# A change to a kernel

A Trainium2 kernel in Tile for eight cores. Each change is traced through the code before it is run; then its result is given, and at the end why.

## The inputs

From the reference program:

~~~python
kernel_name = 'mk_flamingo_gated_d1_seqx_r4_a30753'
~~~

The reference program's inputs, by name, type and shape, before any split over the cores:

~~~text
x: bfloat16 [32, 256, 256]
ctx_1024: bfloat16 [32, 256, 256]
g_xattn: bfloat16 [1]
g_ffn: bfloat16 [1]
L0_xattn_Wq: bfloat16 [256, 1024]
L0_xattn_Wkv: bfloat16 [256, 2048]
L0_xattn_Wout: bfloat16 [1024, 256]
L0_xattn_bout: bfloat16 [256]
L0_ffn_ln1_g: bfloat16 [256]
L0_ffn_ln1_b: bfloat16 [256]
L0_ffn_w1: bfloat16 [1024, 256]
L0_ffn_b1: bfloat16 [1024]
L0_ffn_ln2_g: bfloat16 [1024]
L0_ffn_ln2_b: bfloat16 [1024]
L0_ffn_w2: bfloat16 [256, 1024]
L0_ffn_b2: bfloat16 [256]
~~~

## The kernel

This version passes the check below.

~~~python
import ml_dtypes
import numpy as np
from concourse import mybir
F32 = mybir.dt.float32
BF16 = mybir.dt.bfloat16
FP16 = mybir.dt.float16
AF = mybir.ActivationFunctionType
OP = mybir.AluOpType
AX = mybir.AxisListType
ET = mybir.EngineType
P = 128
D = 256
H = 1024
NT = 8
G = 2
NG = NT // G
MAGIC = 1536.0
LN_EPS = 1e-5
FLOOR = 1e-5
def input_shard_spec():
    cores = ("core_a", "core_b", "hbm")
    return {"x": (cores, None, None), "ctx_1024": (cores, None, None)}
def kernel(tc, ins, outs):
    nc = tc.nc
    out = outs[0]
    ident_bf = nc.inline_tensor(np.eye(P, dtype=ml_dtypes.bfloat16), name="ident_bf")
    ident_hf = nc.inline_tensor(np.eye(P, dtype=np.float16), name="ident_hf")
    x_v = ins["x"][:, :, :].rearrange("b s d -> (b s) d").rearrange("(p j) d -> p j d", p=P)
    c_v = ins["ctx_1024"][:, :, :].rearrange("b s d -> (b s) d").rearrange("(p j) d -> p j d", p=P)
    out_v = (
        out[:, :, :]
        .rearrange("b s d -> (b s) d")
        .rearrange("(r p j) d -> p r (j d)", r=8, p=P)
    )
    with (
        tc.sbuf_pool(name="const", bufs=1) as const,
        tc.sbuf_pool(name="work", bufs=3) as work,
        tc.sbuf_pool(name="xst", bufs=4) as xst,
        tc.sbuf_pool(name="small", bufs=6) as small,
        tc.psum_pool(name="psU", bufs=2) as psU,
        tc.psum_pool(name="psY", bufs=1) as psY,
        tc.psum_pool(name="psX", bufs=1) as psX,
        tc.psum_pool(name="psQ", bufs=1) as psQ,
        tc.psum_pool(name="psO", bufs=1) as psO,
    ):
        idb = const.tile([P, P], BF16, name="idb")
        idh = const.tile([P, P], FP16, name="idh")
        wv = const.tile([P, 2, H], BF16, name="wv")
        wo = const.tile([P, 8, D], BF16, name="wo")
        w1 = const.tile([P, 8 * D], BF16, name="w1")
        w2 = const.tile([P, 2 * H], BF16, name="w2")
        xs = [const.tile([P, G * D], BF16, name=f"xs{g}") for g in range(NG)]
        cs = [const.tile([P, G * D], BF16, name=f"cs{g}") for g in range(NG)]
        b1row = const.tile([1, H], BF16, name="b1row")
        borow = const.tile([1, D], BF16, name="borow")
        bog = const.tile([1, G * D], BF16, name="bog")
        ones1 = const.tile([1, P], BF16, name="ones1")
        onesf = const.tile([P, P], F32, name="onesf")
        b2b = const.tile([P, D], BF16, name="b2b")
        g1b = const.tile([P, G * D], BF16, name="g1b")
        l1b = const.tile([P, G * D], BF16, name="l1b")
        g2b = const.tile([P, H], BF16, name="g2b")
        l2b = const.tile([P, H], BF16, name="l2b")
        gates = const.tile([P, 2], BF16, name="gates")
        def bcast(k):
            return ins[k][:].partition_broadcast(P)
        def half(v, g):
            return v[:, g * G : (g + 1) * G, :].rearrange("p j d -> p (j d)")
        nc.scalar.preload_act_table(AF.Gelu)
        nc.sync.dma_start(idb[:], ident_bf[:])
        nc.scalar.dma_start(gates[:, 0:1], bcast("g_xattn"))
        nc.sync.dma_start(wv[:], ins["L0_xattn_Wkv"][:, H : 2 * H].rearrange("(k p) f -> p k f", p=P))
        nc.scalar.dma_start(wo[:], ins["L0_xattn_Wout"][:, :].rearrange("(k p) f -> p k f", p=P))
        nc.sync.dma_start(cs[0][:], half(c_v, 0))
        nc.sync.dma_start(xs[0][:], half(x_v, 0))
        nc.gpsimd.dma_start(borow[:], ins["L0_xattn_bout"][:].partition_broadcast(1))
        nc.gpsimd.dma_start(idh[:], ident_hf[:])
        nc.sync.dma_start(w1[:].rearrange("p (k f) -> p k f", k=8), ins["L0_ffn_w1"][:, :].rearrange("(k p) f -> p k f", p=P))
        for i in range(G):
            nc.gpsimd.dma_start(g1b[:, i * D : (i + 1) * D], bcast("L0_ffn_ln1_g"))
            nc.gpsimd.dma_start(l1b[:, i * D : (i + 1) * D], bcast("L0_ffn_ln1_b"))
        nc.gpsimd.dma_start(b1row[:], ins["L0_ffn_b1"][:].partition_broadcast(1))
        nc.sync.dma_start(cs[1][:], half(c_v, 1))
        nc.sync.dma_start(xs[1][:], half(x_v, 1))
        nc.gpsimd.dma_start(gates[:, 1:2], bcast("g_ffn"))
        nc.gpsimd.dma_start(b2b[:], bcast("L0_ffn_b2"))
        nc.gpsimd.dma_start(g2b[:], bcast("L0_ffn_ln2_g"))
        nc.gpsimd.dma_start(l2b[:], bcast("L0_ffn_ln2_b"))
        nc.sync.dma_start(w2[:].rearrange("p (k f) -> p k f", k=2), ins["L0_ffn_w2"][:, :].rearrange("(k p) f -> p k f", p=P))
        for g in range(2, NG):
            nc.sync.dma_start(cs[g][:], half(c_v, g))
            nc.sync.dma_start(xs[g][:], half(x_v, g))
        nc.vector.memset(ones1[:], 1.0)
        nc.vector.memset(onesf[:], 1.0)
        mhalf = const.tile([P, G], F32, name="mhalf")
        nc.vector.memset(mhalf[:], -0.5)
        tgx = const.tile([P, 1], F32, name="tgx")
        nc.scalar.activation(tgx[:], gates[:, 0:1], AF.Tanh)
        wvT = const.tile([P, 8, D], BF16, name="wvT")
        for h in range(2):
            pt = (psX if h == 0 else psQ).tile([P, 4, D], BF16, tag="T")
            for i in range(4):
                for c in range(2):
                    n = h * 4 + i
                    nc.tensor.transpose(pt[:, i, c * P : (c + 1) * P], wv[:, c, n * P : (n + 1) * P], idb[:])
            nc.vector.tensor_copy(wvT[:, h * 4 : h * 4 + 4, :], pt[:])
        M = const.tile([P, 2, D], BF16, name="M")
        for c in range(2):
            pm = psO.tile([P, D], F32, tag="O")
            for n in range(8):
                nc.tensor.matmul(pm[:], wvT[:, n, c * P : (c + 1) * P], wo[:, n, :], start=(n == 0), stop=(n == 7))
            nc.scalar.activation(M[:, c, :], pm[:], AF.Copy, scale=tgx[:])
        for i in range(G):
            nc.scalar.activation(bog[:, i * D : (i + 1) * D], borow[:], AF.Copy, scale=tgx[0:1, :])
        def absmean(w, name):
            scr = work.tile([P, 2048], BF16, tag="wscr")
            tot = const.tile([P, 1], F32, name=name + "tot")
            nc.scalar.activation(scr[:], w[:], AF.Abs, accum_out=tot[:])
            ps = psO.tile([P, 1], F32, tag="O")
            nc.tensor.matmul(ps[:], onesf[:], tot[:], start=True, stop=True)
            mean = const.tile([P, 1], F32, name=name + "mean")
            nc.vector.tensor_scalar(mean[:], ps[:], 1.0 / (D * H), FLOOR, OP.mult, OP.max)
            inv = const.tile([P, 1], F32, name=name + "inv")
            nc.vector.reciprocal(inv[:], mean[:])
            return mean, inv
        def ternary(eng, w, inv, name):
            q = const.tile([P, 2048], FP16, name=name + "q")
            eng.tensor_scalar(q[:], w[:], inv[:], MAGIC, OP.mult, OP.add)
            q2 = const.tile([P, 2048], FP16, name=name + "q2")
            eng.tensor_scalar(q2[:], q[:], MAGIC + 1.0, MAGIC - 1.0, OP.min, OP.max)
            return q2
        xT = {}
        xbs = {}
        us = {}
        def xstage(g):
            pct = psX.tile([P, G, 2, P], BF16, tag="T")
            for i in range(G):
                for c in range(2):
                    nc.tensor.transpose(pct[:, i, c, :], cs[g][:, i * D + c * P : i * D + (c + 1) * P], idb[:])
            ctT = xst.tile([P, G, 2, P], BF16, tag="ctT")
            nc.scalar.copy(ctT[:], pct[:])
            py = psY.tile([P, G * D], F32, tag="Y")
            for i in range(G):
                sl = slice(i * D, (i + 1) * D)
                nc.tensor.matmul(py[:, sl], idb[:], xs[g][:, sl], start=True, stop=False)
                nc.tensor.matmul(py[:, sl], ones1[:], bog[:, sl], start=False, stop=False)
                for c in range(2):
                    nc.tensor.matmul(py[:, sl], ctT[:, i, c, :], M[:, c, :], start=False, stop=(c == 1))
            st = small.tile([P, G, 6], F32, tag="st")
            mv = small.tile([P, G, 2], F32, tag="mv")
            for i in range(G):
                nc.vector.bn_stats(st[:, i, :], py[:, i * D : (i + 1) * D])
            for i in range(G):
                nc.vector.bn_aggr(mv[:, i, :], st[:, i, :])
            vv = small.tile([P, G], F32, tag="vv")
            nc.vector.tensor_scalar(vv[:], mv[:, :, 1], 1.0 + LN_EPS, LN_EPS * LN_EPS, OP.mult, OP.add)
            rr = small.tile([P, G], F32, tag="rr")
            nc.gpsimd.tensor_tensor(rr[:], vv[:], mhalf[:], OP.pow)
            xb = xst.tile([P, G * D], F32, tag="xb")
            nc.vector.tensor_tensor(xb[:], py[:], b2g[:], OP.add)
            nmr = small.tile([P, G], F32, tag="nmr")
            nc.vector.scalar_tensor_tensor(nmr[:], mv[:, :, 0], -1.0, rr[:], OP.mult, OP.mult)
            z = xst.tile([P, G * D], BF16, tag="z")
            for i in range(G):
                sl = slice(i * D, (i + 1) * D)
                nc.scalar.activation(z[:, sl], py[:, sl], AF.Identity, bias=nmr[:, i : i + 1], scale=rr[:, i : i + 1])
            z2 = xst.tile([P, G * D], BF16, tag="z2")
            h1 = xst.tile([P, G, D], BF16, tag="h1")
            nc.vector.tensor_tensor(z2[:], z[:], g1b[:], OP.mult)
            nc.vector.tensor_tensor(h1[:].rearrange("p a b -> p (a b)"), z2[:], l1b[:], OP.add)
            am = small.tile([P, G], F32, tag="am")
            nc.vector.tensor_reduce(am[:], h1[:], AX.X, OP.max, apply_absolute_value=True)
            amc = small.tile([P, G], F32, tag="amc")
            nc.vector.tensor_scalar(amc[:], am[:], FLOOR, 1.0 / 127.0, OP.max, OP.mult)
            s1 = small.tile([P, G], F32, tag="s1")
            nc.vector.reciprocal(s1[:], amc[:])
            stp = small.tile([P, G], F32, tag="stp")
            nc.vector.tensor_scalar(stp[:], amc[:], mw1[:], None, OP.mult)
            q1 = xst.tile([P, G, D], FP16, tag="q1")
            hd = xst.tile([P, G, D], BF16, tag="hd")
            for i in range(G):
                nc.gpsimd.tensor_scalar(q1[:, i, :], h1[:, i, :], s1[:, i : i + 1], MAGIC, OP.mult, OP.add)
                nc.gpsimd.tensor_scalar(hd[:, i, :], q1[:, i, :], -MAGIC, stp[:, i : i + 1], OP.add, OP.mult)
            pht = psX.tile([P, G, 2, P], BF16, tag="T")
            for i in range(G):
                for c in range(2):
                    nc.tensor.transpose(pht[:, i, c, :], hd[:, i, c * P : (c + 1) * P], idb[:])
            hT = xst.tile([P, G, 2, P], BF16, tag="hT")
            nc.scalar.copy(hT[:], pht[:])
            xT[g] = hT
            xbs[g] = xb
        def main_a(j):
            g, i = divmod(j, G)
            hT = xT[g]
            pu = psU.tile([P, H], F32, tag="U")
            for f in range(2):
                sl = slice(f * 512, (f + 1) * 512)
                nc.tensor.matmul(pu[:, sl], ones1[:], b1row[:, sl], start=True, stop=False)
                for c in range(2):
                    nc.tensor.matmul(pu[:, sl], hT[:, i, c, :], w1T[:, c, sl], start=False, stop=(c == 1))
            u = work.tile([P, H], BF16, tag="u")
            su = small.tile([P, 2], F32, tag="su")
            nc.scalar.activation(u[:], pu[:], AF.Gelu, accum_out=su[:, 0:1])
            scr = work.tile([P, H], BF16, tag="scr")
            nc.scalar.activation(scr[:], u[:], AF.Square, scale=1.0 / 32.0, accum_out=su[:, 1:2])
            nm2 = small.tile([P, 1], F32, tag="nm2")
            nc.vector.scalar_tensor_tensor(nm2[:], su[:, 0:1], -1.0 / (H * H), su[:, 0:1], OP.mult, OP.mult)
            var = small.tile([P, 1], F32, tag="var")
            nc.vector.tensor_scalar(var[:], nm2[:], su[:, 1:2], 0.0, OP.add, OP.max)
            vae = small.tile([P, 1], F32, tag="vae")
            nc.vector.tensor_scalar(vae[:], var[:], LN_EPS, None, OP.add)
            r2 = small.tile([P, 1], F32, tag="r2")
            nc.gpsimd.tensor_tensor(r2[:], vae[:], mhalf[:, 0:1], OP.pow)
            me = small.tile([P, 1], F32, tag="me")
            nc.vector.tensor_scalar(me[:], su[:, 0:1], 1.0 / H, None, OP.mult)
            t = work.tile([P, H], BF16, tag="t")
            nc.vector.tensor_scalar(t[:], u[:], me[:], r2[:], OP.subtract, OP.mult)
            a = work.tile([P, H], BF16, tag="a")
            nc.gpsimd.tensor_tensor(a[:], t[:], g2b[:], OP.mult)
            c2 = work.tile([P, H], BF16, tag="c2")
            nc.vector.tensor_tensor(c2[:], a[:], l2b[:], OP.add)
            am2 = small.tile([P, 1], F32, tag="am2")
            nc.vector.tensor_reduce(am2[:], c2[:], AX.X, OP.max, apply_absolute_value=True)
            ac2 = small.tile([P, 1], F32, tag="ac2")
            nc.vector.tensor_scalar(ac2[:], am2[:], FLOOR, 1.0 / 127.0, OP.max, OP.mult)
            s2 = small.tile([P, 1], F32, tag="s2")
            nc.vector.reciprocal(s2[:], ac2[:])
            dq = small.tile([P, 1], F32, tag="dq")
            nc.gpsimd.tensor_scalar(dq[:], ac2[:], sc2[:], 1.0, OP.mult, OP.mult)
            q2 = work.tile([P, H], FP16, tag="q2")
            nc.vector.tensor_scalar(q2[:], c2[:], s2[:], MAGIC, OP.mult, OP.add)
            us[j] = (q2, dq)
        def main_b(j):
            g, i = divmod(j, G)
            q2, dq = us.pop(j)
            pq = psQ.tile([P, H], FP16, tag="T")
            for n in range(8):
                nc.tensor.transpose(pq[:, n * P : (n + 1) * P], q2[:, n * P : (n + 1) * P], idh[:])
            qT = work.tile([P, H], BF16, tag="qT")
            nc.scalar.activation(qT[:], pq[:], AF.Copy, bias=-MAGIC)
            po = psO.tile([P, D], F32, tag="O")
            for n in range(8):
                nc.tensor.matmul(po[:], qT[:, n * P : (n + 1) * P], w2T[:, n, :], start=(n == 0), stop=(n == 7))
            nc.vector.scalar_tensor_tensor(mine[j][:], po[:], dq[:], xbs[g][:, i * D : (i + 1) * D], OP.mult, OP.add)
        mine = [const.tile([P, D], BF16, name=f"mine{j}") for j in range(NT)]
        every = [const.tile([P, 8, D], BF16, name=f"every{j}") for j in range(NT)]
        with tc.collective(
            replica_groups=[list(range(8))], shared_outs=[e[:] for e in every], sems=NT
        ) as cc:
            mw1, inv1 = absmean(w1, "w1")
            w1q = ternary(nc.vector, w1, inv1, "w1")
            w1T = const.tile([P, 2, H], BF16, name="w1T")
            for c in range(2):
                pt = psQ.tile([P, H], FP16, tag="T")
                for n in range(8):
                    nc.tensor.transpose(pt[:, n * P : (n + 1) * P], w1q[:, n * D + c * P : n * D + (c + 1) * P], idh[:])
                nc.vector.tensor_scalar(w1T[:, c, :], pt[:], -MAGIC, None, OP.add)
            tgf = const.tile([P, 1], F32, name="tgf")
            nc.scalar.activation(tgf[:], gates[:, 1:2], AF.Tanh)
            b2g = const.tile([P, G * D], F32, name="b2g")
            for i in range(G):
                nc.gpsimd.tensor_scalar(b2g[:, i * D : (i + 1) * D], b2b[:], tgf[:], 1.0, OP.mult, OP.mult)
            xstage(0)
            xstage(1)
            mw2, inv2 = absmean(w2, "w2")
            w2q = ternary(nc.gpsimd, w2, inv2, "w2")
            w2T = const.tile([P, 8, D], BF16, name="w2T")
            for h in range(2):
                pt = psQ.tile([P, 4, D], FP16, tag="T")
                for i in range(4):
                    for c in range(2):
                        n = h * 4 + i
                        nc.tensor.transpose(pt[:, i, c * P : (c + 1) * P], w2q[:, c * H + n * P : c * H + (n + 1) * P], idh[:])
                nc.scalar.activation(w2T[:, h * 4 : h * 4 + 4, :], pt[:], AF.Copy, bias=-MAGIC)
            sc2 = const.tile([P, 1], F32, name="sc2")
            nc.vector.tensor_scalar(sc2[:], mw2[:], tgf[:], None, OP.mult)
            main_a(0)
            main_a(1)
            xstage(2)
            main_a(2)
            main_b(0)
            main_a(3)
            main_b(1)
            xstage(3)
            main_a(4)
            main_b(2)
            main_a(5)
            main_b(3)
            main_a(6)
            main_b(4)
            main_a(7)
            main_b(5)
            main_b(6)
            main_b(7)
            for j in range(NT):
                inc = cc.remote_dma_broadcast_einops(
                    every[j][:], mine[j][:], remote_sem=cc.sems[j], repeat="R p f -> S p R f"
                )
            for j in range(NT):
                cc.wait_inc(cc.sems[j], inc, acquire=[every[j][:]])
                nc.sync.dma_start(out_v[:, :, j * D : (j + 1) * D], every[j][:])
~~~

## The check

Each version is built for the chip and then run in the instruction-level simulator with its race detector on. The run must end, and the outputs must be finite and agree with the reference within bounds. A version can fail by a data race, a semaphore race, a deadlock, NaN or inf, wrong values, a read of memory that it has not written, or a refusal by the build. The simulator fills memory that was never written with NaN and refuses most reads of bytes that still belong to an earlier tile. Tile gives a tile its slot at its first write; tiles of one tag take their slots in the order in which the code first writes them, while other ready work may be reordered; a deadlock over slots is found when the kernel is built.

## Change 1, to the kernel above

~~~diff
--- before.py
+++ after.py
@@ -73,20 +73,20 @@
         nc.scalar.dma_start(wo[:], ins["L0_xattn_Wout"][:, :].rearrange("(k p) f -> p k f", p=P))
         nc.sync.dma_start(cs[0][:], half(c_v, 0))
         nc.sync.dma_start(xs[0][:], half(x_v, 0))
+        nc.scalar.dma_start(w1[:].rearrange("p (k f) -> p k f", k=8), ins["L0_ffn_w1"][:, :].rearrange("(k p) f -> p k f", p=P))
         nc.gpsimd.dma_start(borow[:], ins["L0_xattn_bout"][:].partition_broadcast(1))
         nc.gpsimd.dma_start(idh[:], ident_hf[:])
-        nc.sync.dma_start(w1[:].rearrange("p (k f) -> p k f", k=8), ins["L0_ffn_w1"][:, :].rearrange("(k p) f -> p k f", p=P))
         for i in range(G):
             nc.gpsimd.dma_start(g1b[:, i * D : (i + 1) * D], bcast("L0_ffn_ln1_g"))
             nc.gpsimd.dma_start(l1b[:, i * D : (i + 1) * D], bcast("L0_ffn_ln1_b"))
+        nc.gpsimd.dma_start(gates[:, 1:2], bcast("g_ffn"))
+        nc.gpsimd.dma_start(b2b[:], bcast("L0_ffn_b2"))
         nc.gpsimd.dma_start(b1row[:], ins["L0_ffn_b1"][:].partition_broadcast(1))
         nc.sync.dma_start(cs[1][:], half(c_v, 1))
         nc.sync.dma_start(xs[1][:], half(x_v, 1))
-        nc.gpsimd.dma_start(gates[:, 1:2], bcast("g_ffn"))
-        nc.gpsimd.dma_start(b2b[:], bcast("L0_ffn_b2"))
+        nc.sync.dma_start(w2[:].rearrange("p (k f) -> p k f", k=2), ins["L0_ffn_w2"][:, :].rearrange("(k p) f -> p k f", p=P))
         nc.gpsimd.dma_start(g2b[:], bcast("L0_ffn_ln2_g"))
         nc.gpsimd.dma_start(l2b[:], bcast("L0_ffn_ln2_b"))
-        nc.sync.dma_start(w2[:].rearrange("p (k f) -> p k f", k=2), ins["L0_ffn_w2"][:, :].rearrange("(k p) f -> p k f", p=P))
         for g in range(2, NG):
             nc.sync.dma_start(cs[g][:], half(c_v, g))
             nc.sync.dma_start(xs[g][:], half(x_v, g))
@@ -94,45 +94,77 @@
         nc.vector.memset(onesf[:], 1.0)
         mhalf = const.tile([P, G], F32, name="mhalf")
         nc.vector.memset(mhalf[:], -0.5)
+        epst = const.tile([P, 1], F32, name="epst")
+        nc.vector.memset(epst[:], LN_EPS)
         tgx = const.tile([P, 1], F32, name="tgx")
-        nc.scalar.activation(tgx[:], gates[:, 0:1], AF.Tanh)
+        tgf = const.tile([P, 1], F32, name="tgf")
+        b2g = const.tile([P, G * D], F32, name="b2g")
         wvT = const.tile([P, 8, D], BF16, name="wvT")
-        for h in range(2):
-            pt = (psX if h == 0 else psQ).tile([P, 4, D], BF16, tag="T")
-            for i in range(4):
-                for c in range(2):
-                    n = h * 4 + i
-                    nc.tensor.transpose(pt[:, i, c * P : (c + 1) * P], wv[:, c, n * P : (n + 1) * P], idb[:])
-            nc.vector.tensor_copy(wvT[:, h * 4 : h * 4 + 4, :], pt[:])
         M = const.tile([P, 2, D], BF16, name="M")
-        for c in range(2):
-            pm = psO.tile([P, D], F32, tag="O")
-            for n in range(8):
-                nc.tensor.matmul(pm[:], wvT[:, n, c * P : (c + 1) * P], wo[:, n, :], start=(n == 0), stop=(n == 7))
-            nc.scalar.activation(M[:, c, :], pm[:], AF.Copy, scale=tgx[:])
-        for i in range(G):
-            nc.scalar.activation(bog[:, i * D : (i + 1) * D], borow[:], AF.Copy, scale=tgx[0:1, :])
-        def absmean(w, name):
-            scr = work.tile([P, 2048], BF16, tag="wscr")
-            tot = const.tile([P, 1], F32, name=name + "tot")
-            nc.scalar.activation(scr[:], w[:], AF.Abs, accum_out=tot[:])
+        w1T = const.tile([P, 2, H], BF16, name="w1T")
+        w2T = const.tile([P, 8, D], BF16, name="w2T")
+        sc2 = const.tile([P, 1], F32, name="sc2")
+        def fold_m():
+            nc.scalar.activation(tgx[:], gates[:, 0:1], AF.Tanh)
+            for h in range(2):
+                pt = (psX if h == 0 else psQ).tile([P, 4, D], BF16, tag="T")
+                for i in range(4):
+                    for c in range(2):
+                        n = h * 4 + i
+                        nc.tensor.transpose(pt[:, i, c * P : (c + 1) * P], wv[:, c, n * P : (n + 1) * P], idb[:])
+                nc.vector.tensor_copy(wvT[:, h * 4 : h * 4 + 4, :], pt[:])
+            for i in range(G):
+                nc.scalar.activation(bog[:, i * D : (i + 1) * D], borow[:], AF.Copy, scale=tgx[0:1, :])
+            for c in range(2):
+                pm = (psO if c == 0 else psY).tile([P, D], F32, tag="O" if c == 0 else "Y")
+                for n in range(8):
+                    nc.tensor.matmul(pm[:], wvT[:, n, c * P : (c + 1) * P], wo[:, n, :], start=(n == 0), stop=(n == 7))
+                nc.scalar.activation(M[:, c, :], pm[:], AF.Copy, scale=tgx[:])
+        def ternary(w, name, dst, dst_eng):
+            tot = const.tile([P, 2], F32, name=name + "tot")
+            scr = work.tile([P, H], BF16, tag="scr")
+            nc.scalar.activation(scr[:], w[:, 0:H], AF.Abs, accum_out=tot[:, 0:1])
+            nc.vector.tensor_reduce(tot[:, 1:2], w[:, H:], AX.X, OP.add, apply_absolute_value=True)
             ps = psO.tile([P, 1], F32, tag="O")
-            nc.tensor.matmul(ps[:], onesf[:], tot[:], start=True, stop=True)
+            nc.tensor.matmul(ps[:], onesf[:], tot[:, 0:1], start=True, stop=False)
+            nc.tensor.matmul(ps[:], onesf[:], tot[:, 1:2], start=False, stop=True)
             mean = const.tile([P, 1], F32, name=name + "mean")
             nc.vector.tensor_scalar(mean[:], ps[:], 1.0 / (D * H), FLOOR, OP.mult, OP.max)
             inv = const.tile([P, 1], F32, name=name + "inv")
             nc.vector.reciprocal(inv[:], mean[:])
-            return mean, inv
-        def ternary(eng, w, inv, name):
             q = const.tile([P, 2048], FP16, name=name + "q")
-            eng.tensor_scalar(q[:], w[:], inv[:], MAGIC, OP.mult, OP.add)
             q2 = const.tile([P, 2048], FP16, name=name + "q2")
-            eng.tensor_scalar(q2[:], q[:], MAGIC + 1.0, MAGIC - 1.0, OP.min, OP.max)
-            return q2
-        xT = {}
-        xbs = {}
-        us = {}
-        def xstage(g):
+            for f in range(2):
+                sl = slice(f * H, (f + 1) * H)
+                nc.vector.tensor_scalar(q[:, sl], w[:, sl], inv[:], MAGIC, OP.mult, OP.add)
+                nc.vector.tensor_scalar(q2[:, sl], q[:, sl], MAGIC + 1.0, MAGIC - 1.0, OP.min, OP.max)
+            return q2, mean
+        def w1_prep():
+            w1q, mean = ternary(w1, "w1", None, None)
+            pts = [(psQ if c == 0 else psX).tile([P, H], FP16, tag="T", name=f"w1p{c}") for c in range(2)]
+            for n in range(8):
+                for c in range(2):
+                    nc.tensor.transpose(pts[c][:, n * P : (n + 1) * P], w1q[:, n * D + c * P : n * D + (c + 1) * P], idh[:])
+            nc.vector.tensor_scalar(w1T[:, 0, :], pts[0][:], -MAGIC, None, OP.add)
+            nc.scalar.activation(w1T[:, 1, :], pts[1][:], AF.Copy, bias=-MAGIC)
+            return mean
+        def w2_prep_a():
+            w2q, mean = ternary(w2, "w2", None, None)
+            nc.vector.tensor_scalar(sc2[:], mean[:], tgf[:], None, OP.mult)
+            return w2q
+        def w2_prep_b(w2q):
+            for h in range(2):
+                pt = psQ.tile([P, 4, D], FP16, tag="T")
+                for i in range(4):
+                    for c in range(2):
+                        n = h * 4 + i
+                        nc.tensor.transpose(pt[:, i, c * P : (c + 1) * P], w2q[:, c * H + n * P : c * H + (n + 1) * P], idh[:])
+                if h == 0:
+                    nc.scalar.activation(w2T[:, 0:4, :], pt[:], AF.Copy, bias=-MAGIC)
+                else:
+                    nc.vector.tensor_scalar(w2T[:, 4:8, :], pt[:], -MAGIC, None, OP.add)
+        xS = {}
+        def x_pe(g):
             pct = psX.tile([P, G, 2, P], BF16, tag="T")
             for i in range(G):
                 for c in range(2):
@@ -146,6 +178,9 @@
                 nc.tensor.matmul(py[:, sl], ones1[:], bog[:, sl], start=False, stop=False)
                 for c in range(2):
                     nc.tensor.matmul(py[:, sl], ctT[:, i, c, :], M[:, c, :], start=False, stop=(c == 1))
+            xS[g] = py
+        def x_early(g):
+            py = xS[g]
             st = small.tile([P, G, 6], F32, tag="st")
             mv = small.tile([P, G, 2], F32, tag="mv")
             for i in range(G):
@@ -164,6 +199,9 @@
             for i in range(G):
                 sl = slice(i * D, (i + 1) * D)
                 nc.scalar.activation(z[:, sl], py[:, sl], AF.Identity, bias=nmr[:, i : i + 1], scale=rr[:, i : i + 1])
+            xS[g] = (z, xb)
+        def x_late(g, eng):
+            z, xb = xS[g]
             z2 = xst.tile([P, G * D], BF16, tag="z2")
             h1 = xst.tile([P, G, D], BF16, tag="h1")
             nc.vector.tensor_tensor(z2[:], z[:], g1b[:], OP.mult)
@@ -179,48 +217,67 @@
             q1 = xst.tile([P, G, D], FP16, tag="q1")
             hd = xst.tile([P, G, D], BF16, tag="hd")
             for i in range(G):
-                nc.gpsimd.tensor_scalar(q1[:, i, :], h1[:, i, :], s1[:, i : i + 1], MAGIC, OP.mult, OP.add)
-                nc.gpsimd.tensor_scalar(hd[:, i, :], q1[:, i, :], -MAGIC, stp[:, i : i + 1], OP.add, OP.mult)
+                eng.tensor_scalar(q1[:, i, :], h1[:, i, :], s1[:, i : i + 1], MAGIC, OP.mult, OP.add)
+                eng.tensor_scalar(hd[:, i, :], q1[:, i, :], -MAGIC, stp[:, i : i + 1], OP.add, OP.mult)
+            xS[g] = (hd, xb)
+        def x_tr(g):
+            hd, xb = xS[g]
             pht = psX.tile([P, G, 2, P], BF16, tag="T")
             for i in range(G):
                 for c in range(2):
                     nc.tensor.transpose(pht[:, i, c, :], hd[:, i, c * P : (c + 1) * P], idb[:])
             hT = xst.tile([P, G, 2, P], BF16, tag="hT")
             nc.scalar.copy(hT[:], pht[:])
-            xT[g] = hT
-            xbs[g] = xb
-        def main_a(j):
+            xS[g] = (hT, xb)
+        S = {}
+        def mm1(j):
+            if j >= NT:
+                return
             g, i = divmod(j, G)
-            hT = xT[g]
+            hT = xS[g][0]
             pu = psU.tile([P, H], F32, tag="U")
             for f in range(2):
                 sl = slice(f * 512, (f + 1) * 512)
                 nc.tensor.matmul(pu[:, sl], ones1[:], b1row[:, sl], start=True, stop=False)
                 for c in range(2):
                     nc.tensor.matmul(pu[:, sl], hT[:, i, c, :], w1T[:, c, sl], start=False, stop=(c == 1))
+            S[j] = pu
+        def gelu(j):
+            pu = S[j]
             u = work.tile([P, H], BF16, tag="u")
             su = small.tile([P, 2], F32, tag="su")
             nc.scalar.activation(u[:], pu[:], AF.Gelu, accum_out=su[:, 0:1])
             scr = work.tile([P, H], BF16, tag="scr")
             nc.scalar.activation(scr[:], u[:], AF.Square, scale=1.0 / 32.0, accum_out=su[:, 1:2])
-            nm2 = small.tile([P, 1], F32, tag="nm2")
-            nc.vector.scalar_tensor_tensor(nm2[:], su[:, 0:1], -1.0 / (H * H), su[:, 0:1], OP.mult, OP.mult)
-            var = small.tile([P, 1], F32, tag="var")
-            nc.vector.tensor_scalar(var[:], nm2[:], su[:, 1:2], 0.0, OP.add, OP.max)
+            S[j] = (u, su)
+        def stats(j):
+            u, su = S[j]
+            me = small.tile([P, 1], F32, tag="me")
+            nc.vector.tensor_scalar(me[:], su[:, 0:1], 1.0 / H, None, OP.mult)
+            nm = small.tile([P, 1], F32, tag="nm")
+            nc.vector.scalar_tensor_tensor(nm[:], me[:], me[:], epst[:], OP.mult, OP.subtract)
             vae = small.tile([P, 1], F32, tag="vae")
-            nc.vector.tensor_scalar(vae[:], var[:], LN_EPS, None, OP.add)
+            nc.vector.tensor_scalar(vae[:], su[:, 1:2], nm[:], LN_EPS, OP.subtract, OP.max)
             r2 = small.tile([P, 1], F32, tag="r2")
             nc.gpsimd.tensor_tensor(r2[:], vae[:], mhalf[:, 0:1], OP.pow)
-            me = small.tile([P, 1], F32, tag="me")
-            nc.vector.tensor_scalar(me[:], su[:, 0:1], 1.0 / H, None, OP.mult)
+            S[j] = (u, me, r2)
+        def norm(j):
+            u, me, r2 = S[j]
             t = work.tile([P, H], BF16, tag="t")
             nc.vector.tensor_scalar(t[:], u[:], me[:], r2[:], OP.subtract, OP.mult)
             a = work.tile([P, H], BF16, tag="a")
             nc.gpsimd.tensor_tensor(a[:], t[:], g2b[:], OP.mult)
+            S[j] = a
+        def addb(j):
             c2 = work.tile([P, H], BF16, tag="c2")
-            nc.vector.tensor_tensor(c2[:], a[:], l2b[:], OP.add)
+            nc.vector.tensor_tensor(c2[:], S[j][:], l2b[:], OP.add)
+            S[j] = c2
+        def amax(j):
             am2 = small.tile([P, 1], F32, tag="am2")
-            nc.vector.tensor_reduce(am2[:], c2[:], AX.X, OP.max, apply_absolute_value=True)
+            nc.vector.tensor_reduce(am2[:], S[j][:], AX.X, OP.max, apply_absolute_value=True)
+            S[j] = (S[j], am2)
+        def quant(j):
+            c2, am2 = S[j]
             ac2 = small.tile([P, 1], F32, tag="ac2")
             nc.vector.tensor_scalar(ac2[:], am2[:], FLOOR, 1.0 / 127.0, OP.max, OP.mult)
             s2 = small.tile([P, 1], F32, tag="s2")
@@ -229,73 +286,88 @@
             nc.gpsimd.tensor_scalar(dq[:], ac2[:], sc2[:], 1.0, OP.mult, OP.mult)
             q2 = work.tile([P, H], FP16, tag="q2")
             nc.vector.tensor_scalar(q2[:], c2[:], s2[:], MAGIC, OP.mult, OP.add)
-            us[j] = (q2, dq)
-        def main_b(j):
-            g, i = divmod(j, G)
-            q2, dq = us.pop(j)
+            S[j] = (q2, dq)
+        def trq(j):
+            q2, dq = S[j]
             pq = psQ.tile([P, H], FP16, tag="T")
             for n in range(8):
                 nc.tensor.transpose(pq[:, n * P : (n + 1) * P], q2[:, n * P : (n + 1) * P], idh[:])
             qT = work.tile([P, H], BF16, tag="qT")
             nc.scalar.activation(qT[:], pq[:], AF.Copy, bias=-MAGIC)
+            S[j] = (qT, dq)
+        def mm2(j):
+            qT, dq = S[j]
             po = psO.tile([P, D], F32, tag="O")
             for n in range(8):
                 nc.tensor.matmul(po[:], qT[:, n * P : (n + 1) * P], w2T[:, n, :], start=(n == 0), stop=(n == 7))
-            nc.vector.scalar_tensor_tensor(mine[j][:], po[:], dq[:], xbs[g][:, i * D : (i + 1) * D], OP.mult, OP.add)
+            S[j] = (po, dq)
+        def fin(j):
+            g, i = divmod(j, G)
+            po, dq = S[j]
+            nc.vector.scalar_tensor_tensor(mine[j][:], po[:], dq[:], xS[g][1][:, i * D : (i + 1) * D], OP.mult, OP.add)
         mine = [const.tile([P, D], BF16, name=f"mine{j}") for j in range(NT)]
         every = [const.tile([P, 8, D], BF16, name=f"every{j}") for j in range(NT)]
-        with tc.collective(
-            replica_groups=[list(range(8))], shared_outs=[e[:] for e in every], sems=NT
-        ) as cc:
-            mw1, inv1 = absmean(w1, "w1")
-            w1q = ternary(nc.vector, w1, inv1, "w1")
-            w1T = const.tile([P, 2, H], BF16, name="w1T")
-            for c in range(2):
-                pt = psQ.tile([P, H], FP16, tag="T")
-                for n in range(8):
-                    nc.tensor.transpose(pt[:, n * P : (n + 1) * P], w1q[:, n * D + c * P : n * D + (c + 1) * P], idh[:])
-                nc.vector.tensor_scalar(w1T[:, c, :], pt[:], -MAGIC, None, OP.add)
-            tgf = const.tile([P, 1], F32, name="tgf")
-            nc.scalar.activation(tgf[:], gates[:, 1:2], AF.Tanh)
-            b2g = const.tile([P, G * D], F32, name="b2g")
-            for i in range(G):
-                nc.gpsimd.tensor_scalar(b2g[:, i * D : (i + 1) * D], b2b[:], tgf[:], 1.0, OP.mult, OP.mult)
-            xstage(0)
-            xstage(1)
-            mw2, inv2 = absmean(w2, "w2")
-            w2q = ternary(nc.gpsimd, w2, inv2, "w2")
-            w2T = const.tile([P, 8, D], BF16, name="w2T")
-            for h in range(2):
-                pt = psQ.tile([P, 4, D], FP16, tag="T")
-                for i in range(4):
-                    for c in range(2):
-                        n = h * 4 + i
-                        nc.tensor.transpose(pt[:, i, c * P : (c + 1) * P], w2q[:, c * H + n * P : c * H + (n + 1) * P], idh[:])
-                nc.scalar.activation(w2T[:, h * 4 : h * 4 + 4, :], pt[:], AF.Copy, bias=-MAGIC)
-            sc2 = const.tile([P, 1], F32, name="sc2")
-            nc.vector.tensor_scalar(sc2[:], mw2[:], tgf[:], None, OP.mult)
-            main_a(0)
-            main_a(1)
-            xstage(2)
-            main_a(2)
-            main_b(0)
-            main_a(3)
-            main_b(1)
-            xstage(3)
-            main_a(4)
-            main_b(2)
-            main_a(5)
-            main_b(3)
-            main_a(6)
-            main_b(4)
-            main_a(7)
-            main_b(5)
-            main_b(6)
-            main_b(7)
-            for j in range(NT):
-                inc = cc.remote_dma_broadcast_einops(
+        def ok(j):
+            return 0 <= j < NT
+        with (
+            tc.collective(replica_groups=[list(range(8))], shared_outs=[e[:] for e in every], sems=NT) as cc,
+            tc.manual_schedule(engines={ET.PE, ET.Activation, ET.DVE, ET.Pool}),
+        ):
+            incs = {}
+            def send(j):
+                incs[j] = cc.remote_dma_broadcast_einops(
                     every[j][:], mine[j][:], remote_sem=cc.sems[j], repeat="R p f -> S p R f"
                 )
+            fold_m()
+            x_pe(0)
+            mw1 = None
+            nc.scalar.activation(tgf[:], gates[:, 1:2], AF.Tanh)
+            for i in range(G):
+                nc.gpsimd.tensor_scalar(b2g[:, i * D : (i + 1) * D], b2b[:], tgf[:], 1.0, OP.mult, OP.mult)
+            x_early(0)
+            mw1 = w1_prep()
+            x_late(0, nc.vector)
+            x_tr(0)
+            x_pe(1)
+            mm1(0)
+            x_early(1)
+            for k in range(NT + 3):
+                j1, j2 = k - 1, k - 2
+                early = {1: 2, 3: 3}.get(k)
+                late = {0: 1, 2: 2, 4: 3}.get(k)
+                if ok(k):
+                    gelu(k)
+                if early:
+                    x_pe(early)
+                if ok(j2):
+                    trq(j2)
+                mm1(k + 1) if late is None else None
+                if early:
+                    x_early(early)
+                if late:
+                    x_late(late, nc.gpsimd)
+                if k == 0:
+                    w2q = w2_prep_a()
+                if ok(j1):
+                    addb(j1)
+                if ok(k):
+                    stats(k)
+                if ok(j1):
+                    amax(j1)
+                if ok(k):
+                    norm(k)
+                if ok(j1):
+                    quant(j1)
+                if late:
+                    x_tr(late)
+                    mm1(k + 1)
+                if k == 0:
+                    w2_prep_b(w2q)
+                if ok(j2):
+                    mm2(j2)
+                    fin(j2)
+                if ok(j2 - 1):
+                    send(j2 - 1)
             for j in range(NT):
-                cc.wait_inc(cc.sems[j], inc, acquire=[every[j][:]])
+                cc.wait_inc(cc.sems[j], incs[j], acquire=[every[j][:]])
                 nc.sync.dma_start(out_v[:, :, j * D : (j + 1) * D], every[j][:])
~~~

### Trace

1. The hunks in order.
   - DMA order: `w1` moves to the scalar queue; `gates[:, 1:2]`, `b2b` and `w2` move earlier.
   - New `epst` [P,1]; `tgf`, `b2g`, `w1T`, `w2T`, `sc2` are allocated earlier.
   - `fold_m()` wraps the M fold; its second `pm` goes to `psY` tag "Y".
   - `ternary` absorbs `absmean`: `tot` [P,2], half on ScalarE, half on VectorE; tag "wscr" is dropped for "scr".
   - `w1_prep` uses `psQ` and `psX`; `w2_prep_a/b` use `psO` and `psQ`.
   - `xstage` splits into `x_pe`, `x_early`, `x_late`, `x_tr`, with state in `xS`.
   - `main_a/main_b` split into `mm1` through `fin`, with state in `S`; the variance formula changes.
   - `tc.manual_schedule` covers four engines; a loop of `NT + 3` trips replaces the call list, and `send(j)` is interleaved.

2. DMA moves. Does any consumer lose its producer? Each destination is still written once, before the compute that reads it in the text. The waits belong to the tiles, so moving `w1` to another issuing queue changes only its time. Closed.

3. PSUM space. `psU` has two slots of [P,1024] F32, 4 KiB each, so 4 banks. `psY`, `psX`, `psQ`, `psO` each take one bank: `py` is 512 × 4 = 2048 bytes, and the largest `psX`/`psQ` tiles are 1024 × 2 = 2048 bytes. The sum is 8 banks, which is what the Trainium skill gives as the partition's count. The new `pm` in "Y" is 1 KiB in a 2 KiB slot.

4. Manual order turns each of the four listed engines into a queue in text order. The question is whether some new tile in a one-slot tag is written before the old tile's last reader in the text.
   - `psX`: fold h=0 (read by DVE `tensor_copy`), pct0 (read by `nc.scalar.copy`), w1p1 (read by `nc.scalar.activation(w1T[:, 1, :]...)`), pht0, pct1, pht1 at k=0, pct2 at k=1, pht2 at k=2, pct3 at k=3, pht3 at k=4. Each reader stands in the same helper as its writer, before the next tile.
   - `psQ`: fold h=1, w1p0, the two w2 tiles at k=0, then `pq` from k=2. Each is evacuated before the next.
   - `psO`: pm c=0, w1 `ps`, w2 `ps` at k=0, then `po`; `fin(j2)` directly follows `mm2(j2)`.
   - `psY`: pm c=1 is read by the M activation before py0. `x_early(0)` holds all readers of py0 (`bn_stats`, `xb`, `z`) and precedes `x_pe(1)`. `x_early(1)` precedes the loop, and py2 is written at k=1; py3 at k=3 follows `x_early(2)` at k=1.
   No forward edge appears.

5. `psU` with two slots. `mm1(0)` precedes the loop, `mm1(1)` comes at k=0 after `gelu(0)`, and `mm1(2)` at k=1 reuses slot 0, whose reader `gelu(0)` ran at k=0. At k=6 `mm1(7)` reuses the slot of `gelu(5)`. At k=7 and later `mm1` returns at `j >= NT`.

6. Does `mm1` see hT and not an earlier state of `xS`? It reads `xS[g][0]`. Trip k=0: `x_tr(1)`, then `mm1(1)` with g=0, already transposed. k=1: `mm1(2)`, g=1, done by `x_tr(1)`. k=2: `x_tr(2)`, then `mm1(3)`, g=1. k=3: `mm1(4)`, g=2, transposed at k=2. k=4: `x_tr(3)`, then `mm1(5)`. k=5: `mm1(6)`, g=3, transposed at k=4. All are hT. `fin` takes `xS[g][1]`, which is `xb` in all later states; at k=2 `fin(0)` uses g=0.

7. The `S[j]` states: pu, (u, su), (u, me, r2), a, c2, (c2, am2), (q2, dq), (qT, dq), (po, dq). For j=0: `gelu`, `stats`, `norm` at k=0; `addb`, `amax`, `quant` at k=1; `trq`, `mm2`, `fin` at k=2; `send(0)` at k=3. For j=7: `gelu` at k=7, `quant` at k=8, `fin` at k=9, `send(7)` at k=10, the last of `range(11)`. The tuple each step unpacks matches.

8. SBUF slots. `u` (3 slots) is written at k and last read by `norm(k)`; `q2` is written at j+1 and read at j+2; `dq` (6 slots) lives from j+1 to j+2. The "scr" tiles have no readers beyond their writer. Each `xst` tag has four tiles in four slots. No reuse precedes a last read. SBUF growth is `epst` and a few columns, while three 4 KiB "wscr" slots go away.

9. Initialisation by name. `tgf` is written by Tanh before `b2g`, and `b2g` before `x_early(0)`. `mw1` is None until `w1_prep()` returns, and its first reader is `x_late(0, nc.vector)` after that; the closure reads the current value. `sc2` is written in `w2_prep_a` at k=0, and first read in `quant(0)` at k=1. `w2T` is filled by `w2_prep_b` at k=0, read at k=2. `bog` and `M` are filled in `fold_m()` before `x_pe(0)`. `epst` is memset. None is read unwritten.

10. Values. `nm` = me·me − eps; `vae` = max(su[1] − nm, eps). With `scale=1.0 / 32.0`, su[1] is the sum of u²/1024, the mean square, so vae = var + eps clamped at eps, the same as before. The absolute sum is split into two columns of `tot`, and two fp32 matmuls into one `ps` (`start=True` then `start=False`) add them; the first clears the bits as the Trainium skill's PSUM page requires. Normalising by `1.0 / (D * H)` still fits 2 × 1024 × 128 elements. The two `w1T` halves subtract MAGIC on two engines with equal results.

11. Operand legality. The VectorE reduce writes fp32, so nothing accumulates in low precision. `scalar_tensor_tensor` takes `me[:]` as pointer scalar, fp32 beside fp32. `vae` has a pointer and an immediate. The GpSimd operands are all SBUF: `x_late` reads `h1`, `s1`, `stp`. `xb` reads one PSUM tensor and one SBUF tensor. PSUM writes come only from TensorE.

12. Bank conflicts. The two `pts` are in different banks, and ScalarE and VectorE evacuate them at once. `py` has VectorE and ScalarE readers in one bank: xb and nmr precede z on VectorE, z waits for nmr, and same-tensor bank accesses of two engines are serialised by the framework.

13. Sends. `mine[j]` is written by `fin(j)` one trip before `send(j)`. Each j has its own `cc.sems[j]`, a single send per core, and `incs[j]` filled before the wait loop. Could the earlier sends block an engine for a peer? Every core runs the same text, and the waits for arrival come only after all sends, so no core waits for these arrivals before sending. How the manual region places the send instructions is not printed; the printed order has no cycle.

14. Weighing. The riskiest access is the one-slot `psY` and `psX` reuse under fixed engine order, which `x_early` before the next `x_pe`, and the evacuation inside each helper, close. No fault was found; what remains uncertain is the scheduler region around the collective. The forecast is that the version passes.

Verdict before the run: it passes the check (chance of passing: 80 in 100).

### Result

The version passed the check.

## Why change 1 passed

A near version failed with a data race:

~~~text
concourse.bass_interp.WorkerRaceCondition: Worker process crashed during simulation: 1 (exit code 1), 2 (exit code 1), 3 (exit code 1), 4 (exit code 1), 5 (exit code 1), 6 (exit code 1), 7 (exit code 1), 8 (exit code 1)
Worker 1 raised bass_rust.RaceCondition: Multi-core race on every7_201: prior op issued by core 0, current op issued by core 0 (detected on core 0)
WRITE(every7_201) without proper synchronization with prior op WRITE(every7_201) that updates collective_7_88 to 2, but this WRITE only waited on collective_7_88 >= 0.
[cut]
~~~

From that version to this one:

~~~diff
--- before.py
+++ after.py
@@ -369,5 +369,4 @@
                 if ok(j2 - 1):
                     send(j2 - 1)
-            send(NT - 1)
             for j in range(NT):
                 cc.wait_inc(cc.sems[j], incs[j], acquire=[every[j][:]])
~~~

The place most easily broken is the new send schedule. In `for k in range(NT + 3)` the guard `if ok(j2 - 1): send(j2 - 1)` sends index k − 3, so trips k = 3 to 10 send 0 to 7, each once; the last trip sends 7, one trip after `fin(7)` at k = 9.

The near version also had `send(NT - 1)` after the loop, a second broadcast of `mine[7]` into `every[7]` on `cc.sems[7]`. The message names that pair: a WRITE of `every7_201` against a prior WRITE of `every7_201` that "updates collective_7_88 to 2", while the later one "only waited on collective_7_88 >= 0". Both come from core 0. A push adds 2 per sender to every receiver's semaphore, so the 2 is one sender's first push; nothing makes the second wait for it. `cc.wait_inc` comes after and only declares a count, holding this core's later accesses to `every[j]`, so it orders no send.

The rule, from the message and the way pushes count: two pushes into the same bytes of a buffer need an ordering between them. The eight senders' pushes into `every[j]` need none among themselves, because `repeat="R p f -> S p R f"` gives each sender its own slice. Removing the line leaves one push per sender per buffer. The one-slot `psY` and `psX` reuse is kept free of a slot deadlock by each reader standing before the next writer in the text.

On a chip. No chip run of this version is shown, and a pass in the simulator leaves that open.

The trace in hindsight. The forecast was right. Step 7 decided it by running the loop to `send(7)` at k=10, "the last of `range(11)`", and step 13 by "a single send per core"; the count is 8 sends for 8 semaphores, which is exactly what the near version broke. The result settles, for the simulator, the doubt in step 13 about how the manual region places the sends, which rested on lines not printed, and the PSUM slot order of steps 4 and 5. The claim in step 12 that same-bank accesses are serialised is consistent with the pass.

To carry over. When broadcasts are moved from a separate loop into a software-pipelined loop, run the loop's last trip and count the sends per destination buffer, including any epilogue call: a second push by one core into the same slice of a buffer is unordered with the first unless something makes it wait.
